# Rebalancing the last row-scaling blocks between the Vector and Scalar engines in the preparation phase, and moving the unit numbering to the end of the Vector stream

A Trainium2 kernel in raw Bass, reviewed for correctness before it was run.

## The reference

~~~python
import numpy as np
import jax
import jax.numpy as jnp
def _softmax(x, axis=-1):
    return jax.nn.softmax(x, axis=axis)
def _gelu(x):
    return jax.nn.gelu(x, approximate=True)
def _silu(x):
    return jax.nn.silu(x)
def _sigmoid(x):
    return jax.nn.sigmoid(x)
def _layernorm(x, axis=-1, eps=1e-05):
    m = jnp.mean(x, axis=axis, keepdims=True)
    v = jnp.var(x, axis=axis, keepdims=True)
    return (x - m) / jnp.sqrt(v + eps)
def _scatter_add(tgt, idx, src, axis=0):
    return tgt.at[idx].add(src)
def _segment_sum(src, seg, n):
    return jax.ops.segment_sum(src, seg, n)
kernel_name = 'mk_gps_d1_gnn_r8_a67115'
def setup_inputs(seed: int=0):
    np.random.seed(seed)
    _w = jnp.asarray
    def _rec_inputs():
        import jax
        import jax.numpy as jnp
        _gk = jax.random.key(seed)
        x = -0.0001913 + 0.9998 * jax.random.normal(jax.random.fold_in(_gk, 1), (6250, 256), jnp.float32)
        src = jax.random.randint(jax.random.fold_in(_gk, 2), (200000,), 0, 6250, jnp.int32)
        dst = jax.random.randint(jax.random.fold_in(_gk, 3), (200000,), 0, 6250, jnp.int32)
        _o = jnp.argsort(dst, stable=True)
        src = src[_o]
        dst = dst[_o]
        return (x, src, dst)
    x, src, dst = _rec_inputs()
    def _L0_gnn_setup():
        import jax, jax.numpy as jnp
        import numpy as np
        N_NODES = 2500
        N_EDGES = 40000
        D_IN = 256
        D_OUT = 256
        key = jax.random.key(seed)
        k1, k2, k3, k4 = jax.random.split(key, 4)
        A = jax.random.randint(k1, (2, N_EDGES), 0, N_NODES, dtype=jnp.int64)
        X = jax.random.normal(k2, (N_NODES, D_IN), dtype=jnp.float32)
        W = jax.random.normal(k3, (D_IN, D_OUT), dtype=jnp.float32) / np.sqrt(D_IN)
        b = jax.random.normal(k4, (D_OUT,), dtype=jnp.float32) * 0.01
        return {'A': A, 'X': X, 'W': W, 'b': b}
    _L0_gnn_all = _L0_gnn_setup()
    _L0_gnn_in = {k: v for k, v in _L0_gnn_all.items() if k in ('W', 'b')}
    del _L0_gnn_all
    def _L0_mix_setup():
        import jax, jax.numpy as jnp
        import numpy as np
        N, F, C, H = (32, 512, 256, 8)
        D = C // H
        EPS_ATTN = 1e-06
        EPS_LN = 1e-05
        def layer_norm(x, g, b):
            mu = jnp.mean(x, axis=-1, keepdims=True)
            var = jnp.var(x, axis=-1, keepdims=True)
            return (x - mu) * jax.lax.rsqrt(var + EPS_LN) * g + b
        key = jax.random.key(seed)
        ks = jax.random.split(key, 8)
        s = 1.0 / np.sqrt(C)
        return {'x': jax.random.normal(ks[0], (N, F, C), jnp.float32), 'Wqkv': jax.random.uniform(ks[1], (3 * C, C), jnp.float32, -s, s), 'ln1_g': jnp.ones((C,), jnp.float32), 'ln1_b': jnp.zeros((C,), jnp.float32), 'W1': jax.random.uniform(ks[2], (C, C), jnp.float32, -s, s), 'b1': jax.random.uniform(ks[3], (C,), jnp.float32, -s, s), 'W2': jax.random.uniform(ks[4], (C, C), jnp.float32, -s, s), 'b2': jax.random.uniform(ks[5], (C,), jnp.float32, -s, s), 'ln2_g': jnp.ones((C,), jnp.float32), 'ln2_b': jnp.zeros((C,), jnp.float32)}
    _L0_mix_all = _L0_mix_setup()
    _L0_mix_in = {k: v for k, v in _L0_mix_all.items() if k in ('Wqkv', 'ln1_g', 'ln1_b', 'W1', 'b1', 'W2', 'b2', 'ln2_g', 'ln2_b')}
    del _L0_mix_all
    def _L0_ffn_setup():
        import math
        import jax, jax.numpy as jnp
        import numpy as np
        CAPACITY_FACTOR = 1.25
        key = jax.random.key(seed)
        ks = jax.random.split(key, 5)
        B, L, D, F, E = (8, 1024, 256, 1024, 8)
        h = jax.random.normal(ks[0], (B, L, D), dtype=jnp.float32)
        gate_w = jax.random.normal(ks[1], (D, E), dtype=jnp.float32) * 0.02
        gate_b = jnp.zeros((E,), dtype=jnp.float32)
        w1 = jax.random.normal(ks[2], (E, D, F), dtype=jnp.float32) * (1.0 / math.sqrt(D))
        b1 = jnp.zeros((E, F), dtype=jnp.float32)
        w2 = jax.random.normal(ks[3], (E, F, D), dtype=jnp.float32) * (1.0 / math.sqrt(F))
        b2 = jnp.zeros((E, D), dtype=jnp.float32)
        return {'h': h, 'gate_w': gate_w, 'gate_b': gate_b, 'w1': w1, 'b1': b1, 'w2': w2, 'b2': b2}
    _L0_ffn_all = _L0_ffn_setup()
    _L0_ffn_in = {k: v for k, v in _L0_ffn_all.items() if k in ('gate_w', 'gate_b', 'w1', 'b1', 'w2', 'b2')}
    del _L0_ffn_all
    return {'x': x, 'src': src, 'dst': dst, 'L0_gnn_W': _L0_gnn_in['W'], 'L0_gnn_b': _L0_gnn_in['b'], 'L0_mix_Wqkv': _L0_mix_in['Wqkv'], 'L0_mix_ln1_g': _L0_mix_in['ln1_g'], 'L0_mix_ln1_b': _L0_mix_in['ln1_b'], 'L0_mix_W1': _L0_mix_in['W1'], 'L0_mix_b1': _L0_mix_in['b1'], 'L0_mix_W2': _L0_mix_in['W2'], 'L0_mix_b2': _L0_mix_in['b2'], 'L0_mix_ln2_g': _L0_mix_in['ln2_g'], 'L0_mix_ln2_b': _L0_mix_in['ln2_b'], 'L0_ffn_gate_w': _L0_ffn_in['gate_w'], 'L0_ffn_gate_b': _L0_ffn_in['gate_b'], 'L0_ffn_w1': _L0_ffn_in['w1'], 'L0_ffn_b1': _L0_ffn_in['b1'], 'L0_ffn_w2': _L0_ffn_in['w2'], 'L0_ffn_b2': _L0_ffn_in['b2']}
def reference(x, src, dst, L0_gnn_W, L0_gnn_b, L0_mix_Wqkv, L0_mix_ln1_g, L0_mix_ln1_b, L0_mix_W1, L0_mix_b1, L0_mix_W2, L0_mix_b2, L0_mix_ln2_g, L0_mix_ln2_b, L0_ffn_gate_w, L0_ffn_gate_b, L0_ffn_w1, L0_ffn_b1, L0_ffn_w2, L0_ffn_b2):
    import jax
    import jax.numpy as jnp
    def _L0_gnn_ref(A, X, W, b):
        import jax, jax.numpy as jnp
        import numpy as np
        N_NODES = 2500
        N_EDGES = 40000
        D_IN = 256
        D_OUT = 256
        N = X.shape[0]
        loop = jnp.arange(N, dtype=A.dtype)
        src = jnp.concatenate([A[0], loop])
        dst = jnp.concatenate([A[1], loop])
        deg = jax.ops.segment_sum(jnp.ones_like(dst, dtype=X.dtype), dst, num_segments=N)
        dinv = jnp.where(deg > 0, jax.lax.rsqrt(deg), 0.0)
        norm = dinv[src] * dinv[dst]
        h = X @ W
        msgs = h[src] * norm[:, None]
        out = jax.ops.segment_sum(msgs, dst, num_segments=N) + b
        return jax.nn.relu(out)
    def _L0_mix_ref(x, Wqkv, ln1_g, ln1_b, W1, b1, W2, b2, ln2_g, ln2_b):
        import jax, jax.numpy as jnp
        import numpy as np
        N, F, C, H = (32, 512, 256, 8)
        D = C // H
        EPS_ATTN = 1e-06
        EPS_LN = 1e-05
        def layer_norm(x, g, b):
            mu = jnp.mean(x, axis=-1, keepdims=True)
            var = jnp.var(x, axis=-1, keepdims=True)
            return (x - mu) * jax.lax.rsqrt(var + EPS_LN) * g + b
        n, f, c = x.shape
        qkv = jnp.einsum('nfc,oc->nfo', x, Wqkv)
        q, k, v = jnp.split(qkv, 3, axis=-1)
        q = q.reshape(n, f, H, D)
        k = k.reshape(n, f, H, D)
        v = v.reshape(n, f, H, D)
        q = jax.nn.elu(q) + 1.0
        k = jax.nn.elu(k) + 1.0
        kv = jnp.einsum('nshd,nshm->nhmd', k, v)
        ksum = jnp.sum(k, axis=1)
        z = 1.0 / (jnp.einsum('nlhd,nhd->nlh', q, ksum) + EPS_ATTN)
        t = jnp.einsum('nlhd,nhmd,nlh->nlhm', q, kv, z)
        t = t.reshape(n, f, c)
        x1 = layer_norm(t + x, ln1_g, ln1_b)
        h = jax.nn.gelu(jnp.einsum('nfc,oc->nfo', x1, W1) + b1, approximate=False)
        y = jnp.einsum('nfc,oc->nfo', h, W2) + b2
        return layer_norm(y + x1, ln2_g, ln2_b)
    def _L0_ffn_ref(h, gate_w, gate_b, w1, b1, w2, b2):
        import math
        import jax, jax.numpy as jnp
        import numpy as np
        CAPACITY_FACTOR = 1.25
        B, L, D = h.shape
        E = gate_w.shape[1]
        T = B * L
        C = max(1, math.ceil(CAPACITY_FACTOR * T / E))
        x = h.reshape(T, D)
        logits = x @ gate_w + gate_b
        probs = jax.nn.softmax(logits, axis=-1)
        idx = jnp.argmax(probs, axis=-1)
        prb = jnp.take_along_axis(probs, idx[:, None], axis=1)[:, 0]
        one_hot = jax.nn.one_hot(idx, E, dtype=jnp.float32)
        pos = (jnp.cumsum(one_hot, axis=0) * one_hot).sum(-1).astype(jnp.int32) - 1
        kept = pos < C
        pos_safe = jnp.where(kept, pos, C)
        buf = jnp.zeros((E, C, D), dtype=h.dtype).at[idx, pos_safe].set(x, mode='drop')
        hmid = jax.nn.relu(jnp.einsum('ecd,edf->ecf', buf, w1) + b1[:, None, :])
        ybuf = jnp.einsum('ecf,efd->ecd', hmid, w2) + b2[:, None, :]
        pos_g = jnp.minimum(pos, C - 1)
        y_tok = ybuf[idx, pos_g] * (prb * kept)[:, None]
        y = y_tok.reshape(B, L, D)
        y = jnp.nan_to_num(y, nan=0.0, posinf=10000.0, neginf=-10000.0)
        return y
    edge_index = jnp.stack([src, dst])
    xn = _layernorm(x, axis=-1)
    x = x + _L0_gnn_ref(edge_index, xn, L0_gnn_W, L0_gnn_b) + _L0_mix_ref(xn[None], L0_mix_Wqkv, L0_mix_ln1_g, L0_mix_ln1_b, L0_mix_W1, L0_mix_b1, L0_mix_W2, L0_mix_b2, L0_mix_ln2_g, L0_mix_ln2_b)[0]
    x = x + _L0_ffn_ref(_layernorm(x, axis=-1)[None], L0_ffn_gate_w, L0_ffn_gate_b, L0_ffn_w1, L0_ffn_b1, L0_ffn_w2, L0_ffn_b2)[0]
    return x
_drawn_inputs = setup_inputs
def setup_inputs(seed=0):
    import zlib
    import numpy as np
    out = dict(_drawn_inputs(seed))
    spreads = {'L0_mix_ln1_g': (1.0, 0.2),
     'L0_mix_ln1_b': (0.0, 0.1),
     'L0_mix_ln2_g': (1.0, 0.2),
     'L0_mix_ln2_b': (0.0, 0.1),
     'L0_ffn_gate_b': (0.0, 0.1),
     'L0_ffn_b1': (0.0, 0.8),
     'L0_ffn_b2': (0.0, 0.8)}
    factors = {'L0_gnn_b': 8.0, 'L0_mix_Wqkv': 8.0, 'L0_mix_b1': 8.0, 'L0_mix_b2': 2.89}
    for name, (base, spread) in spreads.items():
        noise = np.random.default_rng([zlib.crc32(name.encode()), seed]).standard_normal(out[name].shape)
        drawn = base * np.exp(spread * noise) if base else spread * noise
        out[name] = jnp.asarray(drawn.astype(out[name].dtype))
    for name, factor in factors.items():
        out[name] = (out[name] * factor).astype(out[name].dtype)
    return out
~~~

## The kernel before

This version passed the check below.

Parts that the change does not touch are left out, as marked.

~~~python
from contextlib import ExitStack
import numpy as np
import concourse.bass as bass
from concourse import mybir
ALU = mybir.AluOpType
ACT = mybir.ActivationFunctionType
F32 = mybir.dt.float32
F32R = mybir.dt.float32r
BF16 = mybir.dt.bfloat16
I32 = mybir.dt.int32
I16 = mybir.dt.int16
AX = mybir.AxisListType
P = 128
N = 6250
C = 256
CH = C // P
E = 200000
NBLK = -(-N // P)
NPAD = NBLK * P
NCHUNK = -(-E // P)
NT = -(-NCHUNK // P)
EPAD = NT * P * P
PAD_DST = 1 << 20
U = 4
NUNIT = -(-NCHUNK // U)
NTP = -(-NUNIT // P)
PER = 12
NITEM = NUNIT + NBLK - 1
NPASS = -(-2 * NITEM // PER)
KVB = 3
NKV = -(-NBLK // KVB)
RING = 48
SELR = 3
LOADED = 4
KEEP = 8
LAG = 2
PSLOT = 3
DEPTH = 3
assert NKV + NBLK + DEPTH <= NPASS
assert NITEM + LOADED <= NTP * P and RING % U == 0 and 0 < KEEP < RING // U and LAG <= LOADED and LAG < SELR
H, DH = 8, C // 8
EXP = 8
F = 1024
CAP = -(-5 * N // (4 * EXP))
ROW = C + 3
NOWHERE = 1 << 17
EPS = 1e-5
EPS_ATTN = 1e-6
FT = F // P
RB = [0, 14, 28, 42, NBLK]
RGM = 14
NOUT = len(RB) - 1
RT = -(-CAP // P)
assert RT <= RING // U
FLT_MAX = 3.4028234e38
LAST = N - (NBLK - 1) * P
CROWS = [0, 9, 17, 25, 33, 41, 46, NBLK]
NBUF = 3
# ... lines 59 to 70 left out
def build(nc, x, srcR, dstR, dstF, gW, gb, WqkvT, ln1g, ln1b, W1T, b1, W2T, b2, ln2g, ln2b, gateW, gateb,
          w1, fb1, w2, fb2, out):
    table = nc.dram_tensor("node_rows", (NPAD, C), F32, kind="Internal").ap()
    feats = nc.dram_tensor("node_features", (NPAD, ROW), F32, kind="Internal").ap()
    with ExitStack() as top:
        names = {}
        def sb(name, shape, dt=F32, st=top):
            return st.enter_context(nc.sbuf_tensor(name, shape, dt))
        def ps(name, shape, st):
            return st.enter_context(nc.psum_tensor(name, shape, F32))
        def sem(name, st=top):
            return st.enter_context(nc.semaphore(name))
# ... lines 83 to 98 left out
        nodes_at = nc.sbuf_base
        acc = sb("acc", [P, NBLK, C])
        res = sb("res", [P, NBLK, ROW])
        nodes_end = nc.sbuf_base
# ... lines 103 to 128 left out
    link(nc.vector.scalar_tensor_tensor(out, tmp, 1.5, out, ALU.add, ALU.mult))
def prepare(nc, mid, sb, ps, sem, g):
    (x, srcR, dstR, dstF, table, acc, res, src_chunk, dst_chunk, unit_item, rstd, nmr, dinv, headmask, ident,
     col, eps_ln, wq_sb, w1t_sb, w2t_sb, dma_w, consts, v1, nbase, sqd) = (g[k] for k in (
        "x", "srcR", "dstR", "dstF", "table", "acc", "res", "src_chunk", "dst_chunk", "unit_item", "rstd", "nmr",
        "dinv", "headmask", "ident", "col", "eps_ln", "wq_sb", "w1t_sb", "w2t_sb", "dma_w", "consts", "v1",
        "nbase", "sqd"))
    GR = 7
    NG = NBLK // GR
    CB = CROWS
    DG = [0, 16, 32, 40, NBLK]
    ND = len(DG) - 1
    NC = len(CB) - 1
    CMAX = 9
    NPR = -(-NBLK // 2)
    HELD = 3
    PB = [0, 8, 16, 24, 32, 36, 40, 45, NBLK]
    NPIECE = len(PB) - 1
    STD = [(0, 3), (3, 5), (5, NG)]
    TB = 4
    NTB = -(-NT // TB)
    SHIFT_AT, DEGREE_AT, SCALE_AT = [15, 22], [15, 22], [(16, 17, 18, 19), (23, 24, 25)]
    ROOT_AT, FLOATS_AT, EDGES_AT = [5, 13, 13], [10, 11, 19, 20], [13, 17, 21, 23]
    LEAD = 2
    assert NG * GR == NBLK and NTB == 4 and all(d + 1 in CB for d in DG[1:-1])
    with ExitStack() as st:
        src_rows = sb("src_rows", [P, NT, P], I32, st)
        dst_rows = sb("dst_rows", [P, NT, P], I32, st)
        first = sb("first", [P, NT], I32, st)
        next_first = sb("next_first", [P, NTP], I32, st)
        gw_sb = sb("gw_sb", [P, CH, C], st=st)
        blk_i = sb("blk_i", [P, 2, NT], I32, st)
        next_blk = sb("next_blk", [P, NTP], I32, st)
        code_f = sb("code_f", [P, 2, NT], st=st)
        key = sb("key", [P, NTP], st=st)
        col256 = sb("col256", [P, 2 * P], st=st)
        part = sb("part", [P, 1], st=st)
        node_n = sb("node_n", [P, NBLK], st=st)
        passed = sb("passed", [P, NTP, 2 * P], BF16, st)
        one_col = sb("one_col", [P, 1], BF16, st)
        one_lo = sb("one_lo", [P, NT, P], BF16, st)
        one_hi = sb("one_hi", [P, NT, NBLK], BF16, st)
        below = sb("below", [P, P], st=st)
        ones = sb("ones_p", [P, P], st=st)
        next_p = sb("next_p", [P, P], st=st)
        wrap_p = sb("wrap_p", [P, P], st=st)
        firsts = sb("firsts", [P, NBLK], st=st)
        block_n = sb("block_n", [NBLK, P], st=st)
        chunk_f = sb("chunk_f", [P, NBLK], st=st)
# ... lines 178 to 187 left out
        spare = sb("spare", [P, 1], st=st)
        rowscale = sb("rowscale", [P, NBLK], st=st)
        p_row = ps("p_row", [P, 512], st)
        p_deg = ps("p_deg", [P, 512], st)
# ... lines 192 to 196 left out
        dma_x = [sem(f"dma_x{i}", st) for i in range(NG)]
        arrived = g["arrived"]
        dma_tab = sem("dma_tab", st)
        onehots, firsts_ps, firsts_sb, chunk_ok, place_ok, shifted = (
            sem(n, st) for n in ("onehots", "firsts_ps", "firsts_sb", "chunk_ok", "place_ok", "shifted"))
        passed_ok, rows_ok = sem("passed_ok", st), sem("rows_ok", st)
        list_ps, listed, numbered = sem("list_ps", st), sem("listed", st), sem("numbered", st)
        raw, stat = sem("raw", st), sem("stat", st)
        dve = sem("dve1", st)
        std_ok, rstd_ok = sem("std_ok", st), sem("rstd_ok", st)
        mean_ps, centred = sem("mean_ps", st), sem("centred", st)
        made, xT_ok, h_out = sem("made", st), sem("xT_ok", st), sem("h_out", st)
        even_ok, odd_ok = sem("even_ok", st), sem("odd_ok", st)
        deg_ok, deg_std, dinv_ok = (sem(n, st) for n in ("deg_ok", "deg_std", "dinv_ok"))
        compared = sem("compared", st)
        block = st.enter_context(nc.Block())
        def known(gi):
            return DG[gi], DG[gi + 1]
        def blocks_of(t):
            return range(2 * t, min(2 * t + 2, NBLK))
        def h_slot(b):
            return p_h[b // 2 % HELD][:, b % 2 * C:b % 2 * C + C]
        def group_blocks(gi, odd, lo=0, hi=NBLK):
            return [b for b in range(*known(gi)) if b % 2 == odd][lo:hi]
        def parts(gi):
            return CB.index(DG[gi + 1] + 1) if gi + 1 < ND else NC
        def wait_rows(eng, k):
            eng.wait_ge(arrived[k], 16 * (CB[k + 1] - CB[k]))
        def tiles(k):
            return range(k * TB, min(k * TB + TB, NT))
        @block.sync
        def _(sp):
            with nc.allow_non_contiguous_dma("first destination of every chunk"):
                sp.dma_start(first[:], dstF[0:NT * P].rearrange("(t p) -> p t", p=P)).then_inc(dma_first, 16)
            for i in range(NG):
                sp.dma_start(res[:, i * GR:(i + 1) * GR, 0:C],
                             x[i * GR * P:(i + 1) * GR * P, :].rearrange("(b p) c -> p b c", p=P)
                             ).then_inc(dma_x[i], 16)
                if i == 0:
                    sp.dma_start(gw_sb[:], g["gW"].rearrange("(k p) c -> p k c", p=P)).then_inc(dma_gw, 16)
                if i == 1:
                    full, rest = NTP - 1, NT * P // U - (NTP - 1) * P
                    sp.wait_ge(consts, 2)
                    with nc.allow_non_contiguous_dma("first destination after every unit of chunks"):
                        sp.dma_start(next_first[:, 0:full],
                                     dstF[U:U + U * full * P].rearrange("(t p q) -> p t q", p=P, q=U)[:, :, 0]
                                     ).then_inc(dma_nextf, 16)
                        sp.dma_start(next_first[0:rest, full:NTP],
                                     dstF[U + U * full * P:U + U * full * P + U * rest - U + 1:U]
                                     .rearrange("(p a) -> p a", a=1)).then_inc(dma_nextf, 16)
                if i == NG - 1:
                    sp.dma_start(src_rows[:], srcR[0:NT * P, :].rearrange("(t p) e -> p t e", p=P)
                                 ).then_inc(dma_rows, 16)
                    sp.dma_start(dst_rows[:], dstR[0:NT * P, :].rearrange("(t p) e -> p t e", p=P)
                                 ).then_inc(dma_rows, 16)
            sp.dma_start(wq_sb[:], g["WqkvT"].rearrange("(k p) c -> p k c", p=P)).then_inc(dma_w, 16)
            sp.dma_start(w1t_sb[:], g["W1T"].rearrange("(k p) c -> p k c", p=P)).then_inc(dma_w, 16)
            sp.dma_start(w2t_sb[:], g["W2T"].rearrange("(k p) c -> p k c", p=P)).then_inc(dma_w, 16)
            sp.dma_start(g["gate_sb"][:], g["gateW"].rearrange("(k p) c -> p k c", p=P)).then_inc(dma_w, 16)
            for k, v in (("gb", g["gb"]), ("ln2g", g["ln2g"]), ("ln2b", g["ln2b"])):
                sp.dma_start(g["bias_b"][k][:], v.rearrange("(a c) -> a c", a=1).broadcast_to([P, C])
                             ).then_inc(dma_w, 16)
            sp.dma_start(g["gateb_b"][:], g["gateb"].rearrange("(a c) -> a c", a=1).broadcast_to([P, EXP])
                         ).then_inc(dma_w, 16)
            sp.dma_start(g["b2row"][:], g["b2"].rearrange("(a c) -> a c", a=1)).then_inc(dma_w, 16)
            with nc.allow_non_contiguous_dma("first destination after every unit of chunks, in a row"):
                sp.dma_start(g["unit_next"][0:1, 0:NUNIT],
                             dstF[U:U * (NUNIT + 1)].rearrange("(a k q) -> a k q", a=1, q=U)[:, :, 0]
                             ).then_inc(g["dma_next"], 16)
            with nc.allow_non_contiguous_dma("small per-feature columns"):
                for k in ("b1", "ln1g", "ln1b"):
                    sp.dma_start(g["cols"][k][:], g[k].rearrange("(k p) -> p k", p=P)).then_inc(dma_w, 16)
            for k in range(NPIECE):
                lo, hi = PB[k], PB[k + 1]
                sp.wait_ge(even_ok, (hi + 1) // 2)
                sp.wait_ge(odd_ok, hi // 2)
                sp.dma_start(table[lo * P:hi * P, :].rearrange("(b p) c -> p b c", p=P), acc[:, lo:hi, 0:C]
                             ).then_inc(dma_tab, 16)
            sp.wait_ge(dma_tab, 16 * NPIECE)
        @block.gpsimd
        def _(pool):
            nc.gpsimd.iota(col[:], [[1, P]], 0, 0, allow_small_or_imprecise_dtypes=True).then_inc(consts, 1)
            nc.gpsimd.memset(next_first[:], PAD_DST).then_inc(consts, 1)
            nc.gpsimd.memset(below[:], 1.0).then_inc(consts, 1)
            nc.gpsimd.memset(ones[:], 1.0).then_inc(consts, 1)
            nc.gpsimd.memset(eps_ln[:], EPS).then_inc(consts, 1)
            nc.gpsimd.memset(ident[:], 0.0).then_inc(consts, 1)
            pool.wait_ge(consts, 6)
            nc.gpsimd.affine_select(below[:], below[:], [[1, P]], ALU.is_gt, 0.0, 0, -1).then_inc(consts, 1)
            nc.gpsimd.affine_select(ident[:], ident[:], [[-1, P]], ALU.not_equal, 1.0, 0, 1).then_inc(consts, 1)
            nc.gpsimd.iota(node_n[:], [[P, NBLK]], 0, 1, allow_small_or_imprecise_dtypes=True).then_inc(consts, 1)
            nc.gpsimd.iota(col256[:], [[1, 2 * P]], 0, 0, allow_small_or_imprecise_dtypes=True).then_inc(consts, 1)
            nc.gpsimd.iota(part[:], [[0, 1]], 0, 1, allow_small_or_imprecise_dtypes=True).then_inc(consts, 1)
            nc.gpsimd.iota(nbase[:], [[P, NBLK]], 0, 0, allow_small_or_imprecise_dtypes=True).then_inc(consts, 1)
            nc.gpsimd.memset(next_p[:], 0.0).then_inc(consts, 1)
            nc.gpsimd.memset(wrap_p[:], 0.0).then_inc(consts, 1)
            nc.gpsimd.memset(place[:], float(E)).then_inc(consts, 1)
            nc.gpsimd.memset(one_col[:], 1.0).then_inc(consts, 1)
            nc.gpsimd.memset(headmask[:], 1.0).then_inc(consts, 1)
            pool.wait_ge(consts, 17)
# ... lines 297 to 307 left out
            for k in range(NC):
                for b in range(CB[k], CB[k + 1]):
                    nc.gpsimd.indirect_dma_start(crow[:, k, b - CB[k], :], None, dstR,
                                                 bass.IndirectOffsetOnAxis(chunk_i[:, b:b + 1], 0)
                                                 ).then_inc(arrived[k], 16)
        @block.vector
        def _(v):
            n = [0]
            V = nc.vector
# ... lines 317 to 323 left out
            v.wait_ge(dma_first, 16)
            link(V.tensor_scalar(blk_i[:, 0, :], first[:], 7, None, ALU.arith_shift_right))
            link(V.tensor_scalar(blk_i[:, 1, :], first[:], P - 1, None, ALU.bitwise_and))
            link(V.tensor_copy(code_f[:, 0, :], blk_i[:, 0, :]))
            link(V.tensor_copy(code_f[:, 1, :], blk_i[:, 1, :]))
# ... lines 329 to 340 left out
            def centre_weights():
                v.wait_ge(mean_ps, 1)
                for a in range(CH):
                    V.scalar_tensor_tensor(gw_sb[:, a, :], p_h[0][:, 0:C], -1.0 / C, gw_sb[:, a, :], ALU.mult, ALU.add
                                           ).then_inc(centred, 1)
            def raw_means(gi, lo, hi):
                if lo == 0:
                    v.wait_ge(dma_x[gi], 16)
                for u in range(lo, hi):
                    V.bn_stats(stats[:, gi % 2, u, :], res[:, gi * GR + u, 0:C]).then_inc(raw, 1)
            def means(gi):
# ... lines 352 to 362 left out
            def positions(gi):
                lo, hi = CB[gi], CB[gi + 1]
                w, k = slice(lo, hi), hi - lo
                wait_rows(v, gi)
                link(V.tensor_tensor(less[:, 0:k, :], crow[:, gi, 0:k, :],
# ... lines 368 to 373 left out
            def degrees(gi):
                lo, hi = known(gi)
                w = slice(lo, hi)
                v.wait_ge(place_ok, parts(gi))
                v.wait_ge(shifted, gi + 1)
                V.scalar_tensor_tensor(deg[:, w], p_deg[:, w], 1.0, place[:, w], ALU.add, ALU.subtract
                                       ).then_inc(deg_ok, 1)
            def inverse_degrees(gi):
                lo, hi = known(gi)
                w = slice(lo, hi)
                v.wait_ge(rstd_ok, max(i for i in range(len(STD)) if STD[i][0] * GR < hi) + 1)
                v.wait_ge(deg_ok, gi + 1)
                v.wait_ge(deg_std, gi + 1)
# ... lines 387 to 389 left out
                link(V.scalar_tensor_tensor(dinv[:, w], dtmp[:, w], 1.5, dinv[:, w], ALU.add, ALU.mult))
                V.tensor_tensor(rowscale[:, w], dinv[:, w], rstd[:, w], ALU.mult).then_inc(dinv_ok, 1)
            def scaled_odd(gi, lo=0, hi=NBLK):
                v.wait_ge(dinv_ok, gi + 1)
                for b in group_blocks(gi, 1, lo, hi):
                    v.wait_ge(h_out, b // 2 + 1)
                    V.tensor_scalar(acc[:, b, :], acc[:, b, :], rowscale[:, b:b + 1], None, ALU.mult
                                    ).then_inc(odd_ok, 1)
            def units_passed():
                v.wait_ge(dma_nextf, 32)
                link(V.tensor_scalar(next_blk[:], next_first[:], 7, None, ALU.arith_shift_right))
                link(V.tensor_scalar(key[:], next_blk[:], part[:, 0:1], 1.0, ALU.add, ALU.add))
                V.tensor_tensor(passed[:], col256[:].rearrange("p (t e) -> p t e", t=1).broadcast_to([P, NTP, 2 * P]),
                                over_p(key[:], NTP, 2 * P), ALU.is_ge).then_inc(passed_ok, 1)
            def unit_numbers():
                v.wait_ge(list_ps, 1)
                for t in range(NTP):
                    V.tensor_scalar(unit_item[0:1, t * P:(t + 1) * P],
                                    p_row[0:1, t * P:(t + 1) * P],
                                    float(max(t - 1, 0) * P), None, ALU.add).then_inc(numbered, 1)
            def statistics(gi):
                raw_means(gi, 0, GR)
# ... lines 412 to 415 left out
            centre_weights()
            v.wait_ge(consts, 23)
            for gi in range(4):
                statistics(gi)
            inverse_std(0)
            positions(0)
            for gi in range(4, NG):
                statistics(gi)
            positions(1)
            inverse_std(1)
            inverse_std(2)
            scales(0)
            scaled_odd(0)
            positions(2)
            units_passed()
            positions(3)
            degrees(1)
            positions(4)
            inverse_degrees(1)
            scaled_odd(1)
            positions(5)
            degrees(2)
            positions(6)
            inverse_degrees(2)
            degrees(3)
            unit_numbers()
            scaled_odd(2)
            inverse_degrees(3)
            scaled_odd(3)
            v.wait_ge(dinv_ok, ND)
            V.tensor_tensor(sqd[:], deg[:], dinv[:], ALU.mult).then_inc(numbered, 1)
            v.wait_ge(numbered, NTP + 1)
        @block.scalar
        def _(s):
            s.wait_ge(consts, 8)
            nc.scalar.activation(spare[:], eps_ln[:], ACT.Sqrt)
            def root(i):
                w = slice(STD[i][0] * GR, STD[i][1] * GR)
                s.wait_ge(stat, w.stop)
                nc.scalar.activation(rstd[:, w], mv[:, w, 1], ACT.Sqrt, bias=eps_ln[:]).then_inc(std_ok, 1)
            def root_degree(gi):
                lo, hi = known(gi)
                s.wait_ge(deg_ok, gi + 1)
                nc.scalar.activation(dinv[:, lo:hi], deg[:, lo:hi], ACT.Sqrt).then_inc(deg_std, 1)
            def copy(t):
                bs = blocks_of(t)
                s.wait_ge(made, t + 1)
                nc.scalar.copy(acc[:, bs[0]:bs[-1] + 1, 0:C],
                               p_tr[t % 2][:, 0:len(bs) * CH, :].rearrange("p (b a) c -> p b (a c)", a=CH)
                               ).then_inc(xT_ok, 1)
            def products_out(t):
                bs = blocks_of(t)
                s.wait_ge(made, t + LEAD + 1)
                nc.scalar.copy(acc[:, bs[0]:bs[-1] + 1, 0:C],
                               p_h[t % HELD][:, 0:len(bs) * C].rearrange("p (b c) -> p b c", c=C)).then_inc(h_out, 1)
            def scaled_even(gi, lo=0, hi=NBLK):
                s.wait_ge(dinv_ok, gi + 1)
                for b in group_blocks(gi, 0, lo, hi):
                    s.wait_ge(h_out, b // 2 + 1)
                    nc.scalar.activation(acc[:, b, :], acc[:, b, :], ACT.Copy, scale=rowscale[:, b:b + 1]
                                         ).then_inc(even_ok, 1)
            def as_floats(k):
                lo, hi = tiles(k)[0], tiles(k)[-1] + 1
                s.wait_ge(dma_rows, 32)
                for rows in (src_rows, dst_rows):
                    nc.scalar.copy(rows[:, lo:hi, :].bitcast(F32), rows[:, lo:hi, :]).then_inc(rows_ok, 1)
            def edge_columns(k):
                w = slice(k * TB * P, tiles(k)[-1] * P + P)
                s.wait_ge(made, EDGES_AT[k] + 1)
                nc.scalar.copy(src_chunk[:, w], p_row[:, 0:w.stop - w.start]).then_inc(listed, 1)
                nc.scalar.copy(dst_chunk[:, w], p_blk[:, 0:w.stop - w.start]).then_inc(listed, 1)
            for t in range(NPR + LEAD):
                if t < NPR:
                    copy(t)
                if t >= LEAD:
                    products_out(t - LEAD)
                for i, at in enumerate(ROOT_AT):
                    if t == at:
                        root(i)
                if t in FLOATS_AT:
                    as_floats(FLOATS_AT.index(t))
                if t - 1 in EDGES_AT:
                    edge_columns(EDGES_AT.index(t - 1))
                if t in DEGREE_AT:
                    root_degree(DEGREE_AT.index(t))
                for gi, at in enumerate(SCALE_AT):
                    if t in at:
                        scaled_even(gi, 3 * at.index(t), 3 * at.index(t) + 3 * at.count(t))
            for gi in range(len(SCALE_AT), ND):
                root_degree(gi)
            for gi in range(len(SCALE_AT), ND):
                scaled_even(gi)
            s.wait_ge(listed, 2 * NTB)
        @block.tensor
        def _(t_):
            pe = nc.tensor
            t_.wait_ge(onehots, 2)
            for t in range(NT):
                mm = pe.matmul(p_deg[:, 0:NBLK], one_lo[:, t, :], one_hi[:, t, :], start=(t == 0),
                               stop=(t == NT - 1))
            mm.then_inc(firsts_ps, 1)
            t_.wait_ge(consts, 8)
            t_.wait_ge(firsts_sb, 1)
            pe.matmul(p_blk[0:NBLK, 0:P], firsts[:], ones[:], start=True, stop=True).then_inc(firsts_ps, 1)
            t_.wait_ge(firsts_sb, 2)
            pe.matmul(p_deg[:, 0:NBLK], below[:], firsts[:], start=True, stop=False)
            pe.matmul(p_deg[:, 0:NBLK], block_n[:], below[0:NBLK, 0:NBLK], start=False, stop=True
                      ).then_inc(firsts_ps, 1)
            t_.wait_ge(dma_gw, 16)
            for a in range(CH):
                mm = pe.matmul(p_h[0][:, 0:C], ones[:], gw_sb[:, a, :], start=(a == 0), stop=(a == CH - 1))
            mm.then_inc(mean_ps, 1)
            t_.wait_ge(consts, 23)
            def transposes(t):
                bs = blocks_of(t)
                t_.wait_ge(dma_x[bs[-1] // GR], 16)
                wait(t_, xT_ok, t - 1)
# ... lines 533 to 536 left out
            def products(t):
                t_.wait_ge(xT_ok, t + 1)
                if t == 0:
                    t_.wait_ge(centred, CH)
                wait(t_, h_out, t - HELD + 1)
                for b in blocks_of(t):
                    for a in range(CH):
                        mm = pe.matmul(h_slot(b), acc[:, b, a * P:(a + 1) * P], gw_sb[:, a, :], start=(a == 0),
                                       stop=(a == CH - 1))
                return mm
            def shift(gi):
                lo, hi = known(gi)
                t_.wait_ge(place_ok, parts(gi))
                pe.matmul(p_deg[:, lo:hi], next_p[:], place[:, lo:hi], start=True, stop=False)
                pe.matmul(p_deg[:, lo:hi], wrap_p[:], place[:, lo + 1:hi + 1], start=False, stop=True
                          ).then_inc(shifted, 1)
            def edge_columns(k):
                t_.wait_ge(rows_ok, 2 * k + 2)
                wait(t_, listed, 2 * k)
                for rows, bank in ((src_rows, p_row), (dst_rows, p_blk)):
                    for t in tiles(k):
                        pe.transpose(bank[:, t % TB * P:t % TB * P + P], rows[:, t, :].bitcast(F32), ident[:])
            def unit_numbers():
                t_.wait_ge(passed_ok, 1)
                t_.wait_ge(listed, 2 * NTB)
# ... lines 562 to 577 left out
            shift(2)
            unit_numbers()
            shift(3)
def aggregate_and_mix(nc, sb, ps, sem, g):
    (table, acc, res, src_chunk, dst_chunk, unit_item, nbase, sqd, rstd, nmr, kvz, ident, col, wq_sb, w1t_sb, w2t_sb,
     dma_w, v1, headmask) = (g[k] for k in ("table", "acc", "res", "src_chunk", "dst_chunk", "unit_item", "nbase", "sqd", "rstd", "nmr", "kvz",
                              "ident", "col", "wq_sb", "w1t_sb", "w2t_sb", "dma_w", "v1", "headmask"))
    NDMA_W = 12
    first_mix = NKV
    ITEM0 = first_mix * PER // 2
    with ExitStack() as st:
# ... lines 589 to 616 left out
        KSTEP = PER // KVB
        X_AT, Q_AT, Y_AT, A_AT = 0, 4, 8, 10
# ... lines 619 to 683 left out
        def _(pool):
            for c in range(NCHUNK):
                if c % U == 0:
                    wait(pool, free, c - RING + U)
                nc.gpsimd.indirect_dma_start(ring[:, c % RING // U, c % U, :], None, table,
                                             bass.IndirectOffsetOnAxis(src_chunk[:, c:c + 1], 0)
                                             ).then_inc(gathered[c % RING // U], 16)
        @block.tensor
        def _(t_):
# ... lines 693 to 772 left out
            def kv_pass(it, blocks):
                for k in range(PER):
# ... lines 775 to 779 left out
                    if k % KSTEP == 2 and j <= blocks and j < KVB:
                        if not (isinstance(b, int) and b == 0):
                            last = isinstance(b, int) and b == NBLK
                            kv_sums(b - 1, (b - 1) % 2, LAST if last else P, isinstance(b, int) and b == 1, last)
# ... lines 784 to 812 left out
        def _(s):
            s.wait_ge(dma_w, 16 * NDMA_W)
            def key_rows(b):
                if b > 0:
                    s.wait_ge(multiplied, kv_turned(b - 1))
                nc.scalar.activation(xn[:, 0, :], dyn(res, b), ACT.Identity, scale=rstd[:, bass.ds(b, 1)],
                                     bias=nmr[:, bass.ds(b, 1)]).then_inc(kx_ok, 1)
            def keys(b, u):
# ... lines 821 to 827 left out
                wait(s, kv_act, b * 2)
                nc.scalar.activation(kr[:], p_kv[:, 0:C], ACT.Relu, scale=-1.0).then_inc(kr_ok, 1)
                wait(s, k_ok, b - 1)
                if b > 1:
# ... lines 832 to 834 left out
                s.wait_ge(kr_ok, b + 1)
                nc.scalar.activation(ke[:, u, :], kr[:], ACT.Exp, scale=-1.0).then_inc(kv_act, 1)
            def std_t(c):
                s.wait_ge(var1, c + 1)
                nc.scalar.activation(sd1[:], mv1[:, 1:2], ACT.Sqrt, bias=g["eps_ln"][:]).then_inc(std1, 1)
            def normalised_t(c):
                s.wait_ge(n1, c * 5 + 5)
                if c > 0:
                    s.wait_ge(multiplied, x1_turned(c - 1))
                nc.scalar.activation(x1n[:], t[:].rearrange("p a c -> p (a c)"), ACT.Identity, scale=r1[:],
                                     bias=nm1[:]).then_inc(x1n_ok, 1)
            def x1_transposed(c):
                s.wait_ge(multiplied, x1_turned(c))
                for a in range(CH):
                    nc.scalar.activation(x1T[:, a, :], p_t[:, a, :], ACT.Identity,
                                         scale=g["cols"]["ln1g"][:, a:a + 1], bias=g["cols"]["ln1b"][:, a:a + 1]
                                         ).then_inc(x1T_ok, 1)
            def gelu(c):
# ... lines 853 to 859 left out
            def normalised_y(c):
                s.wait_ge(n2, c * 5 + 5)
                nc.scalar.activation(yn[:], p_y[:, 0:C], ACT.Identity, scale=r2[:], bias=nm2[:]
                                     ).then_inc(yn_ok, 1)
            def x_normalised(b):
                if b > 1:
                    s.wait_ge(multiplied, x_turned(b - 2))
                wait(s, t_add, b - 1)
                nc.scalar.activation(xn[:, b % 2, :], dyn(res, b), ACT.Identity, scale=rstd[:, bass.ds(b, 1)],
                                     bias=nmr[:, bass.ds(b, 1)]).then_inc(xn_ok, 1)
            def x_transposed(b):
# ... lines 871 to 874 left out
            def queries(b):
                s.wait_ge(multiplied, queries_made(b))
                wait(s, q_exp, b)
                nc.scalar.activation(qr[:], p_q[:, 0:CH, :], ACT.Relu, scale=-1.0).then_inc(q_rel, 1)
                s.wait_ge(q_rel, b + 1)
                wait(s, qT_ok, b)
                nc.scalar.activation(qe[:], qr[:], ACT.Exp, scale=-1.0).then_inc(q_exp, 1)
            def mix_pass(it):
                b = it - first_mix
# ... lines 884 to 908 left out
        def _(v):
# ... lines 910 to 912 left out
            regs = [v.alloc_register(f"item_unit{i}") for i in range(2 * LOADED)]
            unit = [None] * (2 * LOADED)
            def block_of(i):
                return nc.s_assert_within(i - unit[i % (2 * LOADED)], 0, NBLK - 1,
# ... lines 917 to 929 left out
            def bias(b):
                nc.vector.scalar_tensor_tensor(acc[:, b, 0:C], g["bias_b"]["gb"][:], sqd[:, b:b + 1], acc[:, b, 0:C],
                                               ALU.mult, ALU.add).then_inc(biased, 1)
            def add(j):
                v.wait_ge(multiplied, j + 1)
                wait(v, added, j)
                if j < NBLK:
                    v.wait_ge(biased, j + 1)
                a = acc[:, bass.ds(block_of(j), 1), 0:C].rearrange("p a c -> p (a c)")
                nc.vector.tensor_tensor(a, a, p_item[bank(j)][:, 0:C], ALU.add).then_inc(added, 1)
            def queries(b):
# ... lines 941 to 945 left out
            def attention(b, n):
                if n == 0:
                    v.wait_ge(multiplied, attended(b))
                    nc.vector.tensor_scalar(den[:], p_nd[:, :, P:P + P // DH], EPS_ATTN, None, ALU.add
                                            ).then_inc(den_ok, 1)
                    v.wait_ge(den_ok, 2 * b + 1)
# ... lines 952 to 965 left out
            def norm(b, n, src, ready, made, stt, st_sem, mv, var, sd, std, r, nm, tmp, s_n):
                V = nc.vector
# ... lines 968 to 1019 left out
            def kv_pass(it, blocks):
                for k in range(PER):
                    items(it, k)
                    j = k // KSTEP
                    b = it * KVB + j
                    if k % KSTEP == 2 and j <= blocks and j < KVB and not (isinstance(b, int) and b == 0):
                        keys_of(b - 1, (b - 1) % 2)
            def mix_pass(it):
# ... lines 1028 to 1049 left out
            for a in range(CH):
                nc.vector.tensor_tensor(kvz[:, a, 0:P], p_kk[a][:, 0:P], headmask[:], ALU.mult).then_inc(kvz_st, 1)
                nc.vector.tensor_scalar(kvz[:, a, P:P + P // DH],
                                        headmask[:].rearrange("p (h d) -> p h d", d=DH)[:, :, 0],
                                        p_kk[a][:, P:P + 1], None, ALU.mult).then_inc(kvz_st, 1)
            for it in range(first_mix, first_mix + NBLK + DEPTH):
                mix_pass(it)
            for i in range((first_mix + NBLK + DEPTH) * PER, 2 * (NITEM + LAG)):
                items(0, i)
def tail(nc, sb, ps, sem, g):
    (acc, res, dinv, sqd, ident, col, gate_sb, gateb_b, feats, slot_row, slot_node, dma_out, out, fb1_sb, w1, w2, fb2,
     dma_fb, pads, gathered, arrived) = (g[k] for k in (
        "acc", "res", "dinv", "sqd", "ident", "col", "gate_sb", "gateb_b", "feats", "slot_row", "slot_node", "dma_out",
        "out", "fb1_sb", "w1", "w2", "fb2", "dma_fb", "pads", "gathered", "arrived"))
    NG = len(RB) - 1
    NS = EXP * RT
    GAPS = 2 * RGM
    NPAIR = -(-NBLK // 2)
    XT = 3
    LASTR = CAP - (RT - 1) * P
    PC = 4
    CAPE = -(-CAP // 2) * 2
    NH = (-(-CAPE // 4) * 2, CAPE - -(-CAPE // 4) * 2)
    assert all(b % 2 == 0 for b in RB[:-1]) and max(b - a for a, b in zip(RB, RB[1:])) == RGM
    with ExitStack() as st:
# ... lines 1075 to 1136 left out
        (bh_ok, bl_ok, f1_ps, r_ok, hi_ok, lo_ok, f2_ps, pb_ok, y_ok, fin_ok, sign_ok, kept_ok, sum_ok, o_ok,
         w1h_ok, w1l_ok, w2h_ok, w2l_ok) = (sem("e_" + n, st) for n in (
            "bh", "bl", "f1", "r", "hi", "lo", "f2", "pb", "y", "fin", "sign", "kept", "sum", "o", "w1h", "w1l",
            "w2h", "w2l"))
        block = st.enter_context(nc.Block())
# ... lines 1142 to 1262 left out
        def _(v):
            V = nc.vector
# ... lines 1265 to 1281 left out
            def stats(gi, b):
                v.wait_ge(x2_ok, b + 1)
                V.bn_stats(stt[:, gi % 2, b - RB[gi], :], acc[:, b, :]).then_inc(bn_ok, 1)
            def means(gi):
                v.wait_ge(bn_ok, RB[gi + 1])
# ... lines 1287 to 1425 left out
            def positive(e, t):
                r, s = nrows(t), t % NBUF
                wait_apart(v, y_ok, e * RT + t + 1, dma_fb, 32)
                V.tensor_scalar(kept[0:r, s, :], yv[0:r, s, :], FLT_MAX, None, ALU.is_gt).then_inc(fin_ok, 1)
            def bounded(e, t):
                r, s = nrows(t), t % NBUF
# ... lines 1432 to 1522 left out
        def _(s):
# ... lines 1524 to 1533 left out
            def node_low(gi):
# ... lines 1535 to 1540 left out
                if m < k:
                    nc.scalar.activation(node_of[:, q, m:k, 0, :], one_hi[:, q, m:k, :], ACT.Copy,
                                         scale=node_lo[:, NBLK - 1:NBLK]).then_inc(low_node, 1)
            def root(gi):
                k = size(gi)
                s.wait_ge(var_ok, gi + 1)
                nc.scalar.activation(sdg[:, 0:k], veps[:, 0:k], ACT.Sqrt).then_inc(std, 1)
            def exponent(gi):
                q, k = gi % 2, size(gi)
                s.wait_ge(e_ok, gi + 1)
                nc.scalar.activation(ex[:, q, 0:k], ex[:, q, 0:k], ACT.Exp).then_inc(e_act, 1)
            def scale(t):
                for b in blocks_of(t):
                    s.wait_ge(x2_ok, b + 1)
# ... lines 1555 to 1576 left out
            def bias_of(e, u, t):
                r = nrows(t)
                wait_apart(s, y_ok, e * RT + t - 1, dma_fb, 32)
                nc.scalar.activation(biased[0:r, t % 2, :], fb2_b[0:r, bass.ds(e, 1), :].rearrange("p a c -> p (a c)"),
                                     ACT.Copy, scale=rows[0:r, u, t, C + 2:C + 3]).then_inc(pb_ok, 1)
            def keep_sign(e, t):
                r = nrows(t)
# ... lines 1584 to 1779 left out
_OUT = "out_dram"
def kernel(**inputs):
# ... lines 1782 to 1802 left out
    for k, v in given.items():
        arrays["in_" + k] = np.ascontiguousarray(v)
        args.append(nc.dram_tensor("in_" + k, v.shape, mybir.dt.from_np(v.dtype), kind="ExternalInput").ap())
    out = nc.dram_tensor(_OUT, (NPAD, C), F32, kind="ExternalOutput").ap()
# ... lines 1807 to 1810 left out
~~~

## The change

The end of the preparation phase is bound by scaling the product rows by `rowscale` before they are stored to `table`. The change moves two even blocks of the last group, 42 and 46, from the Scalar engine to the Vector engine through `TAKEN` and `own(b)`, and the store's waits count blocks by owner instead of by parity. The Vector stream also starts part of group 2's scaling before `degrees(3)`. It defers `unit_numbers()` until the rows that the stores wait for have been scaled.

~~~diff
--- before.py
+++ after.py
@@ -149,8 +149,9 @@
     NTB = -(-NT // TB)
     SHIFT_AT, DEGREE_AT, SCALE_AT = [15, 22], [15, 22], [(16, 17, 18, 19), (23, 24, 25)]
     ROOT_AT, FLOATS_AT, EDGES_AT = [5, 13, 13], [10, 11, 19, 20], [13, 17, 21, 23]
     LEAD = 2
+    TAKEN = (42, 46)
     assert NG * GR == NBLK and NTB == 4 and all(d + 1 in CB for d in DG[1:-1])
     with ExitStack() as st:
         src_rows = sb("src_rows", [P, NT, P], I32, st)
         dst_rows = sb("dst_rows", [P, NT, P], I32, st)
@@ -217,8 +218,10 @@
         def h_slot(b):
             return p_h[b // 2 % HELD][:, b % 2 * C:b % 2 * C + C]
         def group_blocks(gi, odd, lo=0, hi=NBLK):
             return [b for b in range(*known(gi)) if b % 2 == odd][lo:hi]
+        def own(b):
+            return b % 2 == 1 or b in TAKEN
         def parts(gi):
             return CB.index(DG[gi + 1] + 1) if gi + 1 < ND else NC
         def wait_rows(eng, k):
             eng.wait_ge(arrived[k], 16 * (CB[k + 1] - CB[k]))
@@ -267,10 +270,10 @@
                 for k in ("b1", "ln1g", "ln1b"):
                     sp.dma_start(g["cols"][k][:], g[k].rearrange("(k p) -> p k", p=P)).then_inc(dma_w, 16)
             for k in range(NPIECE):
                 lo, hi = PB[k], PB[k + 1]
-                sp.wait_ge(even_ok, (hi + 1) // 2)
-                sp.wait_ge(odd_ok, hi // 2)
+                sp.wait_ge(even_ok, sum(not own(b) for b in range(hi)))
+                sp.wait_ge(odd_ok, sum(own(b) for b in range(hi)))
                 sp.dma_start(table[lo * P:hi * P, :].rearrange("(b p) c -> p b c", p=P), acc[:, lo:hi, 0:C]
                              ).then_inc(dma_tab, 16)
             sp.wait_ge(dma_tab, 16 * NPIECE)
         @block.gpsimd
@@ -436,15 +439,20 @@
             positions(5)
             degrees(2)
             positions(6)
             inverse_degrees(2)
+            scaled_odd(2, 0, 2)
             degrees(3)
-            unit_numbers()
-            scaled_odd(2)
+            scaled_odd(2, 2)
             inverse_degrees(3)
-            scaled_odd(3)
+            for b in range(DG[ND - 1], NBLK):
+                if own(b):
+                    v.wait_ge(h_out, b // 2 + 1)
+                    V.tensor_scalar(acc[:, b, :], acc[:, b, :], rowscale[:, b:b + 1], None, ALU.mult
+                                    ).then_inc(odd_ok, 1)
             v.wait_ge(dinv_ok, ND)
             V.tensor_tensor(sqd[:], deg[:], dinv[:], ALU.mult).then_inc(numbered, 1)
+            unit_numbers()
             v.wait_ge(numbered, NTP + 1)
         @block.scalar
         def _(s):
             s.wait_ge(consts, 8)
@@ -502,10 +510,16 @@
                     if t in at:
                         scaled_even(gi, 3 * at.index(t), 3 * at.index(t) + 3 * at.count(t))
             for gi in range(len(SCALE_AT), ND):
                 root_degree(gi)
-            for gi in range(len(SCALE_AT), ND):
+            for gi in range(len(SCALE_AT), ND - 1):
                 scaled_even(gi)
+            s.wait_ge(dinv_ok, ND)
+            for b in range(DG[ND - 1], NBLK):
+                if not own(b):
+                    s.wait_ge(h_out, b // 2 + 1)
+                    nc.scalar.activation(acc[:, b, :], acc[:, b, :], ACT.Copy, scale=rowscale[:, b:b + 1]
+                                         ).then_inc(even_ok, 1)
             s.wait_ge(listed, 2 * NTB)
         @block.tensor
         def _(t_):
             pe = nc.tensor
~~~

## The check

The check is the build for the chip, then a run in the instruction-level simulator with its race detector on. The run must end, and the outputs must be finite and agree with the reference within bounds. The ways it can end:

A. it passes
B. a data race: two accesses to the same memory (SBUF, PSUM or DRAM) that nothing orders, a PSUM bank conflict among them
C. a semaphore race: a wait that different increments can meet, or an increment or clear that is not ordered with a wait and can change what the wait sees
D. deadlock or hang: instructions wait on each other for ever, whether the build finds the cycle, the simulator stops, or the run times out
E. NaN or inf turns up in an output or on the way
F. wrong values: finite, but they differ from the reference by more than the check allows
G. a read of memory that was never written or still holds another tile's data, or an access out of bounds
H. the build refuses the kernel: no space, an operand or instruction that the hardware rules do not allow, or a check of the builder such as low-precision accumulation
I. the chip stops the program with an error

## The review, before the run

**Constants.** NBLK = 49, DG = [0, 16, 32, 40, 49], ND = 4, PB = [0, 8, 16, 24, 32, 36, 40, 45, 49], NTP = 4.

**Store counts (safe).**
- Scalar raises `even_ok` 8 + 8 + 4 times for groups 0 to 2, then for blocks 40, 44 and 48, which makes 23.
- Vector raises `odd_ok` 8 + 8 + 2 + 2 times, then for 41, 42, 43, 45, 46 and 47, which makes 26.
- The piece ending at 45 waits for 22 and 23. Scalar's 22nd is block 44, and Vector's 21st to 23rd are 41, 42 and 43.
- The last piece waits for 23 and 26. Up to block 40 the numbers equal the old ones. Each semaphore has one incrementing engine, in ascending block order.

**Split of group 2 (safe).** `scaled_odd(2, 0, 2)` gives 33 and 35, and `scaled_odd(2, 2)` gives 37 and 39. Both calls keep `v.wait_ge(dinv_ok, gi + 1)`.

**`acc` ownership (safe).** Blocks 42 and 46 are written by Scalar in `products_out(21)` and `products_out(23)`. Vector waits for `h_out` ≥ 22 and ≥ 24. No block has two scalers.

**Deadlock (none found).**
- `degrees(3)` needs `shift(3)`, which follows PE's `unit_numbers()`. The visible part of that waits for `passed_ok` and `listed` ≥ 8. Both are reached without Vector's `unit_numbers()`, so moving it closes no cycle.
- `inverse_degrees(2)` needs `root_degree(2)`, which Scalar issues after its main loop, so every `h_out` has been raised by then.
- `root_degree(3)` needs `degrees(3)`, which now follows only blocks 33 and 35, and those need `dinv_ok` 3.

**PSUM (safe as shown).** `p_row` is read later by Vector, but the code shown has no PE write to it after `list_ps`. `shift(3)` goes to `p_deg`. `degrees(2)` still precedes `positions(6)`, which `shift(3)` waits for.

**`numbered` (safe).** The `sqd` increment now comes before the four of `unit_numbers`. The only visible wait is the final one for 5.

**`rowscale` in the last group: the least trusted place.**
- `inverse_degrees(3)` ends with `V.tensor_tensor(rowscale[:, w], dinv[:, w], rstd[:, w], ALU.mult).then_inc(dinv_ok, 1)`. That instruction is not wrapped in `link`.
- The replaced call `scaled_odd(3)` opened with `v.wait_ge(dinv_ok, gi + 1)`, here 4. The open-coded Vector loop has only `v.wait_ge(h_out, b // 2 + 1)` before reading `rowscale[:, b:b + 1]` as its pointer scalar.
- Scalar's matching loop did get `s.wait_ge(dinv_ok, ND)`. Vector's own `v.wait_ge(dinv_ok, ND)` stands after the loop, in front of `sqd`.

**Can `h_out` supply the order?** No. Block 41 needs `h_out` ≥ 21, raised by `products_out(20)` at t = 22 in Scalar's loop. Scalar has then waited at most for `dinv_ok` 1, and for 2 by t = 23. Even the last `h_out` precedes `root_degree(3)`, which precedes the write of `rowscale[:, 40:49]`. No path leads from that write's completion to the reads.

**Does program order on Vector suffice?** The Trainium skill's VectorE page says the drain between operations does not make a same-engine read-after-write safe. It measures a [P,1] value, used as the next operation's scalar operand, as read stale. The kernel follows that rule elsewhere: `link` in `units_passed`, `wait(v, added, j)` in `add`, and `s.wait_ge(q_rel, b + 1)` in the Scalar `queries`. The read at block 41 directly follows the write, so the race detector should report an unordered write and read of `rowscale`. The simulated values may well be right, so the detector should speak first.

Shapes, dtypes and arithmetic are unchanged. Scaling a block on Vector instead of Scalar is the same fp32 multiply.

Chances: A 9%, B 84%, C 2%, D 2%, E 0.5%, F 1%, G 1%, H 0.5%, I 0%.

Forecast: B

## The result

The version failed with a data race.

~~~text
RaceCondition: Single-core race (core 0)
READ(rowscale) without proper synchronization with prior op WRITE(rowscale) which is DVE instruction #193, but this READ is only synchronized with DVE instructions through #192.
Prior Instruction I-650 : DVE TensorTensor wait:S[dve1]>=42 out=[dt.float32@rowscale_set+40:[[49, 128], [1, 9]]] in=[dt.float32@dinv_set+40:[[49, 128], [1, 9]], dt.float32@rstd_set+40:[[49, 128], [1, 9]]] op=AluOpType.mult  update:S[dinv_ok]++1
Current Instruction I-652 : DVE TensorScalarPtr wait:S[h_out]>=21 out=[dt.float32@acc_set+10496:[[12544, 128], [1, 256]]] in=[dt.float32@acc_set+10496:[[12544, 128], [1, 256]], dt.float32@rowscale_set+41:[[49, 128], [1, 1]]] op0=AluOpType.mult reverse0=False op1=AluOpType.bypass reverse1=False apply_transpose=False is_tensor_scalar_addr=False is_scalar_tensor_tensor=False is_tensor_tensor_scan=False negate_second_output=False  update:S[odd_ok]++1
~~~

## The repair

A later version passed the same check. Against the failing version:

~~~diff
--- before.py
+++ after.py
@@ -438,24 +438,24 @@
             scaled_odd(1)
             positions(5)
             degrees(2)
             positions(6)
             inverse_degrees(2)
             scaled_odd(2, 0, 2)
             degrees(3)
             scaled_odd(2, 2)
             inverse_degrees(3)
+            v.wait_ge(dinv_ok, ND)
             for b in range(DG[ND - 1], NBLK):
                 if own(b):
                     v.wait_ge(h_out, b // 2 + 1)
                     V.tensor_scalar(acc[:, b, :], acc[:, b, :], rowscale[:, b:b + 1], None, ALU.mult
                                     ).then_inc(odd_ok, 1)
-            v.wait_ge(dinv_ok, ND)
             V.tensor_tensor(sqd[:], deg[:], dinv[:], ALU.mult).then_inc(numbered, 1)
             unit_numbers()
             v.wait_ge(numbered, NTP + 1)
         @block.scalar
         def _(s):
             s.wait_ge(consts, 8)
             nc.scalar.activation(spare[:], eps_ln[:], ACT.Sqrt)
             def root(i):
                 w = slice(STD[i][0] * GR, STD[i][1] * GR)
~~~

## Which parts matter

Each of these was run through the same check:

- only the part of the repair at lines 447 to 447 (from `for b in range(DG[ND - 1], NBLK):`) of the failing version: passed the check
- only the part of the repair at lines 452 to 452 (from `v.wait_ge(dinv_ok, ND)`) of the failing version: failed with a data race, as before

## Why

**The fault.** Group 3 covers blocks 40 to 48. Its scale column is written on Vector at the end of `inverse_degrees(3)`:

`V.tensor_tensor(rowscale[:, w], dinv[:, w], rstd[:, w], ALU.mult).then_inc(dinv_ok, 1)`

The version before the change read that column through `scaled_odd(3)`. That function begins with `v.wait_ge(dinv_ok, gi + 1)`, so Vector waited for 4 before its first read. The change replaced the call by an open-coded loop. The loop kept the `h_out` wait and the multiply, and lost the `dinv_ok` wait. The text `v.wait_ge(dinv_ok, ND)` stayed where it had been, after the scaling and in front of `sqd`. There it comes too late for the loop.

**How the message comes about.** The write is I-650. Its output is `rowscale_set+40` over nine columns, and its update is `S[dinv_ok]++1`. The loop starts at b = 40, which is even and not in `TAKEN`, so Vector skips it. The first block that Vector scales is 41.

That is I-652. Its `acc` offset is 10496 = 41 × 256, its scalar operand is `rowscale_set+41`, and its only printed wait is `S[h_out]>=21`, which is 41 // 2 + 1.

`h_out` is raised by Scalar's `products_out`, all of it inside Scalar's main loop. `root_degree(3)` comes after that loop, and `inverse_degrees(3)` waits for `deg_std`, which `root_degree` raises. So every `h_out` increment precedes the write and cannot carry its completion.

The detector therefore finds the read synchronised with DVE instructions only through #192, while the write is #193. That #192 was covered by I-650's own wait, `S[dve1]>=42`, is a likely reading. Part of `inverse_degrees` and the definition of `link` are not printed, so it is not pinned down.

**What the repair does.** It puts `v.wait_ge(dinv_ok, ND)` before the loop and deletes the later copy. The added line alone, at 447, passed. Deleting the old line alone, at 452, failed with a data race as before. So the added wait is the whole cure.

It is a cure and not a silencing of the check. Its threshold of 4 matches the count that `scaled_odd(3)` waited for, and the increment sits on the instruction that writes the column. One wait serves all six blocks of the loop (41, 42, 43, 45, 46, 47) and `sqd` as well, because Vector passes it before any of them.

The deletion is tidying. In the line-447 run both waits were present and the check passed. In the full repair only the early one is present, and the check passed again.

**What had nothing to do with it.** The move of blocks 42 and 46, the counts by `own(b)`, the split of group 2 and the later `unit_numbers()` all remain in the repaired version that passed. Scalar's matching loop kept its own `s.wait_ge(dinv_ok, ND)` and needed no change.

**Not settled.** The tool reported one pair of accesses. Whether it would have flagged the five later reads in the loop, or `sqd` in the run where only line 452 was deleted, is not shown. Whether the simulated values would have been right is not shown either.

## On a chip

It could well do harm: the Trainium skill's VectorE page reports that a [P,1] value used as the next Vector operation's scalar operand, with no semaphore between, was read stale in every trial on trn2. Here block 41's multiply is the next Vector operation in the code after the `rowscale` write, so its rows could be scaled by the column's old content, while the later blocks have an operation in between, which that page says removed the effect. The page's writer was a `tensor_reduce` and this one is a `tensor_tensor`, and this kernel was not run on a chip.

## The review in hindsight

The review was right in letter and in cause. The deciding step was to set the removed call beside the loop that replaced it: "The open-coded Vector loop has only `v.wait_ge(h_out, b // 2 + 1)` before reading `rowscale[:, b:b + 1]` as its pointer scalar." It then asked whether `h_out` could stand in for the lost wait. It closed that by noting that the last `h_out` precedes `root_degree(3)`, which precedes the write.

It also named block 41 as the first read, and the tool's `rowscale_set+41` and `S[h_out]>=21` match that. The items it marked safe, among them the store counts, the split of group 2 and the order of `numbered`, all stand in the repaired version that passed.

## What to carry to other kernels

When a call to a helper is replaced by an open-coded copy of its body, list every wait at the head of the helper and find each one in the copy, ahead of the first read that it guards. A wait with the right semaphore and the right count does nothing for reads that stand before it in the stream. Program order on one engine did not satisfy the race detector here, so a value written by one Vector instruction and read by the next needs a wait that cannot be met before the writer's own increment, or an explicit drain between the two.
